# A change to a kernel

A Trainium2 kernel in Tile for eight cores. Each change is traced through the code before it is run; then its result is given, and at the end why.

## The inputs

From the reference program:

~~~python
kernel_name = 'mk_decoder_preln_d1_seqx_r2_706232'
~~~

The reference program's inputs, by name, type and shape, before any split over the cores:

~~~text
x: bfloat16 [1, 4096, 512]
ctx_1024: bfloat16 [1, 3202, 512]
L0_attn_qk_w: bfloat16 [512, 1024]
L0_attn_qk_b: bfloat16 [1024]
L0_attn_lepe_w: bfloat16 [3, 512, 512]
L0_attn_lepe_b: bfloat16 [512]
L0_xattn_Wk: bfloat16 [512, 512]
L0_xattn_Wv: bfloat16 [512, 512]
L0_xattn_bv: bfloat16 [512]
L0_xattn_Wq: bfloat16 [512, 512]
L0_xattn_bq: bfloat16 [512]
L0_xattn_Wo: bfloat16 [512, 512]
L0_xattn_bo: bfloat16 [512]
L0_ffn_w1: bfloat16 [2048, 512]
L0_ffn_b1: bfloat16 [2048]
L0_ffn_w2: bfloat16 [512, 2048]
L0_ffn_b2: bfloat16 [512]
~~~

## The kernel

This version passes the check below.

~~~python
import numpy as np
import concourse.bass as bass
import concourse.tile as tile
from concourse import mybir
from concourse.libnrt import PhysicalAddress, get_dma_mask_from_physical, logical_to_physical_core_id
BF = mybir.dt.bfloat16
I32 = mybir.dt.int32
F32 = mybir.dt.float32
AF = mybir.ActivationFunctionType
OP = mybir.AluOpType
AX = mybir.AxisListType
W8 = ("core_a", "core_b", "hbm")
N, D, H, KC = 4096, 512, 2048, 3202
R = N // 8
KT = 25
def input_shard_spec():
    return {
        "x": (None, W8, None),
        "L0_ffn_w1": (W8, None),
        "L0_ffn_w2": (W8, None),
        "L0_xattn_Wk": (None, W8),
        "L0_xattn_Wo": (W8, None),
    }
def _bf(a):
    import ml_dtypes
    return np.ascontiguousarray(a).astype(ml_dtypes.bfloat16)
def _tables():
    j = np.arange(256, dtype=np.float64)
    theta = (1.0 / np.float32(10000.0) ** (j.astype(np.float32) / np.float32(256))).astype(np.float32)
    ang = (np.arange(N, dtype=np.float32)[:, None] * theta[None, :]).astype(np.float64)
    cs = np.stack([np.cos(ang), np.sin(ang)], 0)
    rk = cs.reshape(2, 8, 4, 128, 256).transpose(1, 3, 0, 2, 4)
    rq = cs.reshape(2, 8, 512, 2, 128).transpose(1, 4, 0, 3, 2)
    return _bf(rk.reshape(8, 128, 2048)), _bf(rq.reshape(8, 128, 2048))
def kernel(tc, ins, outs):
    nc = tc.nc
    out = outs[0][:]
    ins = {k: v[:] for k, v in ins.items()}
    x = ins["x"][0]
    ctx = ins["ctx_1024"][0]
    qk_w, qk_b = ins["L0_attn_qk_w"], ins["L0_attn_qk_b"]
    lepe_w, lepe_b = ins["L0_attn_lepe_w"], ins["L0_attn_lepe_b"]
    Wk, Wv, bv = ins["L0_xattn_Wk"], ins["L0_xattn_Wv"], ins["L0_xattn_bv"]
    Wq, bq = ins["L0_xattn_Wq"], ins["L0_xattn_bq"]
    Wo, bo = ins["L0_xattn_Wo"], ins["L0_xattn_bo"]
    w1, b1, w2, b2 = (ins["L0_ffn_" + k] for k in ("w1", "b1", "w2", "b2"))
    rk_np, rq_np = _tables()
    rk_d = nc.inline_tensor(rk_np, name="rope_rows")
    rq_d = nc.inline_tensor(rq_np, name="rope_cols")
    id_d = nc.inline_tensor(_bf(np.eye(128)), name="ident_bf")
    hm = np.zeros((8, 128, 2, 8), np.float32)
    for r in range(8):
        for s_, q in enumerate((r - 1, r + 1)):
            if 0 <= q < 8:
                hm[r, :, s_, q] = 1.0
    hm_d = nc.inline_tensor(_bf(hm.reshape(8, 128, 16)), name="halo_mask")
    hs = np.zeros((128, 4, 8), np.float32)
    for p in range(128):
        for tl in range(4):
            hs[p, tl, (tl % 2) * 4 + p // 32] = 1.0 / N
    hs_d = nc.inline_tensor(hs.reshape(128, 32), name="head_sel")
    GR = [list(range(8))]
    GELU = "gelu_and_others"
    import contextlib
    with contextlib.ExitStack() as es:
        sb = es.enter_context(tc.sbuf_pool(name="sb", bufs=1))
        wk = es.enter_context(tc.sbuf_pool(name="wk", bufs=2))
        ps = es.enter_context(tc.psum_pool(name="ps", bufs=1))
        def T(shape, dt, name, **kw):
            return sb.tile(shape, dt, name=name, tag=kw.pop("tag", name), **kw)
        def P(shape, dt, tag, bufs):
            return ps.tile(shape, dt, name=tag, tag=tag, bufs=bufs)
        pid = nc.sync.partition_id()
        xt = T([128, 4, D], BF, "xt")
        ident = T([128, 128], BF, "ident")
        nc.scalar.preload_act_table_set("natural_log_exp_and_others")
        kbr = T([128, D], BF, "kbr")
        qkw = T([128, 4, 1024], BF, "qkw")
        def load_k(eng, c):
            eng.dma_start(out=qkw[:, c:c + 2, 512:1024],
                          in_=qk_w[c * 128:c * 128 + 256, 512:1024].rearrange("(c p) n -> p c n", p=128))
        def load_x(t):
            nc.sync.dma_start(out=xt[:, t, :], in_=x[t * 128:t * 128 + 128, :])
        for t in range(4):
            load_x(t)
        nc.scalar.dma_start(out=ident[:], in_=id_d[:, :])
        nc.gpsimd.dma_start(out=kbr[0:128:32, :], in_=qk_b[512:1024].unsqueeze(0).to_broadcast([4, D]))
        load_k(nc.scalar, 0)
        load_k(nc.scalar, 2)
        vec = T([28, 128], BF, "vec")
        for e in range(2):
            nc.sync.dma_start(
                out=vec[24 + 2 * e:26 + 2 * e, :],
                in_=qk_b[0:512].rearrange("(t p e) -> e t p", p=128, e=2)[e])
        rk = T([128, 2, 4, 256], BF, "rk")
        rq = T([128, 2, 2, 512], BF, "rq")
        nc.sync.dma_start(out=rk[:].rearrange("p a t j -> p (a t j)"), in_=rk_d[bass.ds(pid, 1), :, :].rearrange("o p f -> (o p) f"))
        nc.sync.dma_start(out=qkw[:, :, 0:512], in_=qk_w[:, 0:512].rearrange("(c p) n -> p c n", p=128))
        nc.gpsimd.dma_start(out=vec[0:16, :], in_=b1.rearrange("(t p) -> t p", p=128))
        nc.gpsimd.dma_start(out=vec[16:20, :], in_=bq.rearrange("(t p) -> t p", p=128))
        nc.gpsimd.dma_start(out=vec[20:24, :], in_=bv.rearrange("(t p) -> t p", p=128))
        lbB = T([128, D], BF, "lbB")
        nc.sync.dma_start(out=lbB[:], in_=lepe_b.unsqueeze(0).to_broadcast([128, D]))
        Wq_s = T([128, 4, D], BF, "Wq_s")
        Wv_s = T([128, 4, D], BF, "Wv_s")
        nc.sync.dma_start(out=Wq_s[:], in_=Wq.rearrange("(c p) n -> p c n", p=128))
        Wk_s = T([128, 4, 64], BF, "Wk_s")
        nc.sync.dma_start(out=Wk_s[:], in_=Wk.rearrange("(c p) n -> p c n", p=128))
        Wo_s = T([64, D], BF, "Wo_s")
        nc.sync.dma_start(out=Wo_s[:], in_=Wo[:, :])
        nc.sync.dma_start(out=Wv_s[:], in_=Wv.rearrange("(c p) n -> p c n", p=128))
        csh = T([100, 4, D], BF, "csh")
        nc.sync.dma_start(out=csh[:], in_=ctx[bass.ds(pid * 400, 400), :].rearrange("(j p) d -> p j d", p=100))
        lw = T([128, 3, 4, D], BF, "lw")
        for i in (1, 2, 0):
            nc.sync.dma_start(out=lw[:, i], in_=lepe_w[i].rearrange("(c p) n -> p c n", p=128))
            if i == 1:
                nc.sync.dma_start(out=rq[:].rearrange("p a t n -> p (a t n)"),
                                  in_=rq_d[bass.ds(pid, 1), :, :].rearrange("o p f -> (o p) f"))
        hmask = T([128, 2, 8], BF, "hmask")
        nc.sync.dma_start(out=hmask[:].rearrange("p s r -> p (s r)"), in_=hm_d[bass.ds(pid, 1), :, :].rearrange("o p f -> (o p) f"))
        hsel = T([128, 4, 8], F32, "hsel")
        nc.sync.dma_start(out=hsel[:].rearrange("p a b -> p (a b)"), in_=hs_d[:, :])
        ctNt = T([98, D], BF, "ctNt")
        for g in range(4):
            nc.sync.dma_start(out=ctNt[32 * g:32 * g + 2, :], in_=ctx[3200:3202, :])
        w1_s = T([128, 2, D], BF, "w1_s")
        w2_s = T([64, H], BF, "w2_s")
        eps = T([128, 1], F32, "eps")
        nc.vector.memset(eps[:], 1e-5)
        mhalf = T([128, 1], F32, "mhalf")
        nc.vector.memset(mhalf[:], -0.5)
        mone = T([128, 1], F32, "mone")
        nc.vector.memset(mone[:], -1.0)
        ones_b = T([128, 128], BF, "ones_b")
        nc.vector.memset(ones_b[:], 1.0)
        shA = T([128, 258], BF, "shA")
        shL = T([128, 2], F32, "shL")
        shM = T([128, 4, 64], BF, "shM")
        gM = T([128, 4, 512], BF, "gM")
        gA = T([128, 8, 258], BF, "gA")
        gL = T([128, 8, 2], F32, "gL")
        shKV = T([128, 268], BF, "shKV")
        gKV = T([128, 8, 268], BF, "gKV")
        shB = T([128, 4, 400], BF, "shB")
        gB = T([128, 4, 3200], BF, "gB")
        shC = T([128, 4, 256], BF, "shC")
        gC = T([128, 8, 4, 256], BF, "gC")
        shD = T([128, 16, 64], BF, "shD")
        def gather(cc, dst, src, sem, pat):
            inc = cc.remote_dma_broadcast_einops(dst[:], src[:], remote_sem=sem, repeat=pat)
            cc.wait_inc(sem, inc, acquire=[dst[:]])
        def ln_stats(src, np_, nm, pool=False):
            st = wk.tile([np_, 6], F32, name=nm + "st", tag="st", bufs=4)
            nc.vector.bn_stats(out=st[:], in_=src)
            mv = wk.tile([np_, 2], F32, name=nm + "mv", tag="mv", bufs=4)
            nc.vector.bn_aggr(out=mv[:], in_=st[:])
            rs = wk.tile([np_, 1], F32, name=nm + "rs", tag="rs", bufs=4)
            lg = wk.tile([np_, 1], F32, name=nm + "lg", tag="lg", bufs=4)
            if pool:
                nc.gpsimd.tensor_add(out=lg[:], in0=mv[:, 1:2], in1=eps[0:np_, :])
                nc.gpsimd.tensor_tensor(out=rs[:], in0=lg[:], in1=mhalf[0:np_, :], op=OP.pow)
            else:
                nc.scalar.activation(out=lg[:], in_=mv[:, 1:2], func=AF.Ln, bias=eps[0:np_, :])
                nc.scalar.activation(out=rs[:], in_=lg[:], func=AF.Exp, scale=-0.5)
            return mv, rs
        def layer_norm(src, dst, np_, nm, pool=False):
            mv, rs = ln_stats(src, np_, nm, pool)
            nc.vector.tensor_scalar(out=dst, in0=src, scalar1=mv[:, 0:1], scalar2=rs[:, 0:1],
                                    op0=OP.subtract, op1=OP.mult)
        es.enter_context(tc.manual_schedule(engines={mybir.EngineType.PE, mybir.EngineType.DVE, mybir.EngineType.Activation,
                                                      mybir.EngineType.Pool}))
        first = contextlib.ExitStack()
        cc = first.enter_context(tc.collective(replica_groups=GR, shared_outs=[t[:] for t in (gM, gA, gKV, gB)], sems=4))
        sM, sA, sKV, sB = cc.sems
        xn = T([128, 4, D], BF, "xn")
        xnT = T([128, 4, 514], BF, "xnT")
        kk = T([128, 4, 2, 256], BF, "kk")
        scr = T([128, 12, 4, 256], BF, "scr", tag="ctN")
        ra = scr[:, 0:4]
        ek, rk_, eq, rq_ = (scr[:, 4 + 2 * i:6 + 2 * i].rearrange("p a b j -> p (a b j)").rearrange("p (t n) -> p t n", t=4)
                            for i in range(4))
        krp = T([128, 4, 512], BF, "krp")
        pw = P([128, D], F32, "s", 2)
        def spin(n):
            for _ in range(n):
                nc.tensor.matmul(pw[:], lhsT=ones_b[:], rhs=ones_b[:, 0:1].to_broadcast([128, D]), start=True, stop=True)
        spin(9)
        pks = [P([128, D], F32, "acc", 4) for _ in range(4)]
        def kbias(t):
            nc.tensor.matmul(pks[t][:], lhsT=ones_b[32 * t:32 * t + 1, :], rhs=kbr[32 * t:32 * t + 1, :], start=True, stop=False)
        sts, mvs1, rss = {}, {}, {}
        def bn(key, src, np_):
            sts[key] = wk.tile([np_, 6], F32, name="ln1st", tag="st", bufs=4)
            nc.vector.bn_stats(out=sts[key][:], in_=src)
        def aggr(key, np_):
            mvs1[key] = wk.tile([np_, 2], F32, name="ln1mv", tag="mv", bufs=4)
            nc.vector.bn_aggr(out=mvs1[key][:], in_=sts[key][:])
        def rstd(key, np_):
            rss[key] = wk.tile([np_, 1], F32, name="ln1rs", tag="rs", bufs=4)
            lg = wk.tile([np_, 1], F32, name="ln1lg", tag="lg", bufs=4)
            nc.scalar.activation(out=lg[:], in_=mvs1[key][:, 1:2], func=AF.Ln, bias=eps[0:np_, :])
            nc.scalar.activation(out=rss[key][:], in_=lg[:], func=AF.Exp, scale=-0.5)
        def norm(t):
            nc.vector.tensor_scalar(out=xn[:, t, :], in0=xt[:, t, :], scalar1=mvs1[t][:, 0:1], scalar2=rss[t][:],
                                    op0=OP.subtract, op1=OP.mult)
        def x_tp(t):
            tp = P([128, 4, 128], BF, "t", 2)
            for c in range(4):
                nc.tensor.transpose(tp[:, c, :], xn[:, t, c * 128:(c + 1) * 128], ident[:])
            nc.scalar.copy(out=xnT[:, :, 1 + t * 128:1 + t * 128 + 128], in_=tp[:])
        kes = {}
        def kmm(t, c0=0, c1=4):
            for c in range(c0, c1):
                nc.tensor.matmul(pks[t][:], lhsT=xnT[:, c, 1 + t * 128:129 + t * 128], rhs=qkw[:, c, 512:1024],
                                 start=False, stop=(c == 3))
        def kexp(t):
            pke = pks[t][:].rearrange("p (j e) -> p e j", e=2)
            kes[t] = tuple(v[:, t].rearrange("p (e j) -> p e j", e=2) for v in (ek, rk_))
            nc.scalar.activation(out=kes[t][0], in_=pke, func=AF.Exp)
        def krelu(t):
            nc.scalar.activation(out=kes[t][1], in_=pks[t][:].rearrange("p (j e) -> p e j", e=2), func=AF.Relu)
        def kmin(t):
            nc.vector.tensor_scalar(out=kes[t][0], in0=kes[t][0], scalar1=1.0, scalar2=None, op0=OP.min)
        def kadd(t):
            nc.vector.tensor_add(out=kk[:, t, :, :], in0=kes[t][1], in1=kes[t][0])
        def rp(i, ts, eng):
            a, b = ((0, 0), (1, 1), (0, 1), (1, 0))[i]
            eng.tensor_mul(out=ra[:, i, ts], in0=kk[:, ts, a, :], in1=rk[:, b, ts, :])
        def rp_sub(ts):
            nc.vector.tensor_sub(out=krp[:, ts, 0:256], in0=ra[:, 0, ts], in1=ra[:, 1, ts])
        def rp_add(ts):
            nc.vector.tensor_add(out=krp[:, ts, 256:512], in0=ra[:, 2, ts], in1=ra[:, 3, ts])
        V, G = nc.vector, nc.gpsimd
        TS = [slice(t, t + 1) for t in range(4)]
        def rps(t):
            rp(1, TS[t], G)
            rp(0, TS[t], V)
            rp(3, TS[t], V)
            rp(2, TS[t], G if t < 3 else V)
        def rpa(t):
            rp_sub(TS[t])
            rp_add(TS[t])
        vecT = T([128, 28], F32, "vecT")
        vecTb = T([128, 28], BF, "vecTb")
        bn(0, xt[:, 0, :], 128)
        aggr(0, 128)
        rstd(0, 128)
        bn(1, xt[:, 1, :], 128)
        aggr(1, 128)
        rstd(1, 128)
        norm(0)
        x_tp(0)
        for t in range(4):
            kbias(t)
        norm(1)
        x_tp(1)
        kmm(0)
        bn(2, xt[:, 2, :], 128)
        aggr(2, 128)
        rstd(2, 128)
        bn(3, xt[:, 3, :], 128)
        aggr(3, 128)
        rstd(3, 128)
        norm(2)
        kexp(0)
        kmm(1, 0, 2)
        x_tp(2)
        kmm(1, 2, 4)
        norm(3)
        krelu(0)
        x_tp(3)
        nc.gpsimd.tensor_copy(out=shKV[:, 260:264], in_=xnT[:, :, 512])
        nc.gpsimd.tensor_copy(out=shKV[:, 264:268], in_=xnT[:, :, 1])
        kexp(1)
        krelu(1)
        kmm(2)
        tp = P([128, 28], BF, "t", 2)
        nc.tensor.transpose(tp[:], vec[:], ident[0:28, 0:28])
        kmm(3)
        kmin(0)
        kadd(0)
        kexp(2)
        krelu(2)
        kmin(1)
        rps(0)
        kadd(1)
        kexp(3)
        krelu(3)
        nc.vector.tensor_copy(out=vecT[:], in_=tp[:])
        nc.vector.tensor_copy(out=vecTb[:], in_=tp[:])
        rpa(0)
        kmin(2)
        rps(1)
        kadd(2)
        rpa(1)
        kmin(3)
        rps(2)
        kadd(3)
        rpa(2)
        rps(3)
        rpa(3)
        qT = T([128, 2, 2, R], BF, "qT")
        pqs = {}
        def qmm(bi):
            e, tl = divmod(bi, 2)
            pqs[bi] = P([128, R], F32, "acc", 4)
            for c in range(4):
                w = qkw[:, c, tl * 256:tl * 256 + 256].rearrange("p (j e) -> p e j", e=2)[:, e, :]
                nc.tensor.matmul(pqs[bi][:], lhsT=w, rhs=xnT[:, c, 1:513], start=(c == 0), stop=(c == 3))
        def qexp(bi):
            qe, qr = eq[:, bi], rq_[:, bi]
            nc.scalar.activation(out=qe, in_=pqs[bi][:], func=AF.Exp, bias=vecT[:, 24 + bi:25 + bi])
            nc.scalar.activation(out=qr, in_=pqs[bi][:], func=AF.Relu, bias=vecT[:, 24 + bi:25 + bi])
        def qsum(bi):
            e, tl = divmod(bi, 2)
            qe, qr = eq[:, bi], rq_[:, bi]
            nc.vector.tensor_scalar(out=qe, in0=qe, scalar1=1.0, scalar2=None, op0=OP.min)
            nc.vector.tensor_add(out=qT[:, e, tl, :], in0=qr, in1=qe)
        xl = T([128, 4, D], F32, "xl")
        kvB = T([128, 4, 64], BF, "kvB")
        for t in range(2):
            nc.gpsimd.tensor_add(out=xl[:, t, :], in0=xt[:, t, :], in1=lbB[:])
        qmm(0)
        qmm(1)
        qexp(0)
        pM = P([128, 4, 64], F32, "s", 2)
        for c in range(4):
            for e in range(4):
                nc.tensor.matmul(pM[:, c, :], lhsT=Wq_s[:, e, c * 128:c * 128 + 128], rhs=Wk_s[:, e, :],
                                 start=(e == 0), stop=(e == 3))
        nc.scalar.copy(out=shM[:], in_=pM[:])
        tp = P([128, 4, 64], BF, "t", 2)
        for c in range(4):
            nc.tensor.transpose(tp[:, c, :], Wo_s[:, c * 128:c * 128 + 128], ident[0:64, 0:64])
        WoT = T([128, 4, 64], BF, "WoT")
        nc.scalar.copy(out=WoT[:], in_=tp[:])
        qexp(1)
        qmm(2)
        pU = P([128, 4 * 64 + 2], F32, "s", 2)
        for c in range(4):
            for f in range(4):
                nc.tensor.matmul(pU[:, c * 64:c * 64 + 64], lhsT=Wv_s[:, f, c * 128:c * 128 + 128], rhs=WoT[:, f, :],
                                 start=(f == 0), stop=(f == 3))
        for i, w in enumerate((Wk_s, WoT)):
            for o in (0, 64):
                for e in range(4):
                    v = 16 + 4 * i + e
                    nc.tensor.matmul(pU[o:o + 64, 256 + i:257 + i], lhsT=w[:, e, :], rhs=vecTb[:, v:v + 1],
                                     start=(e == 0), stop=(e == 3))
        qexp(2)
        pkv = P([128, 260], F32, "s", 2)
        for hp in range(4):
            for t in range(4):
                for o in (0, 64):
                    nc.tensor.matmul(pkv[o:o + 64, hp * 64:hp * 64 + 64], lhsT=krp[:, t, hp * 128 + o:hp * 128 + o + 64],
                                     rhs=xn[:, t, hp * 128 + o:hp * 128 + o + 64], start=(t == 0), stop=(t == 3))
        for tl in range(4):
            for t in range(4):
                nc.tensor.matmul(pkv[:, 256 + tl:257 + tl], lhsT=kk[:, t, tl // 2, (tl % 2) * 128:(tl % 2) * 128 + 128],
                                 rhs=ones_b[:, 0:1], start=(t == 0), stop=(t == 3))
        qsum(0)
        nc.vector.tensor_copy(out=shKV[:, 0:260], in_=pkv[:])
        nc.scalar.copy(out=shA[:], in_=pU[:])
        gather(cc, gKV, shKV, sKV, "R p f -> S p R f")
        gather(cc, gM, shM, sM, "R p c f -> S p c (R f)")
        gather(cc, gA, shA, sA, "R p f -> S p R f")
        m_trig = cc.last_trigger
        qsum(1)
        qsum(2)
        qmm(3)
        qexp(3)
        qa = T([128, 4, R], BF, "qa", tag="krp")
        qb = T([128, 4, R], BF, "qb", tag="kk")
        nc.gpsimd.tensor_mul(out=qb[:, 2:4], in0=qT[:, 0], in1=rq[:, 1])
        nc.vector.tensor_mul(out=qa[:, 0:2], in0=qT[:, 0], in1=rq[:, 0])
        qsum(3)
        pcs = {}
        def conv(t, i0, i1):
            if i0 == 0:
                pcs[t] = P([128, D], F32, "acc", 4)
            pc = pcs[t]
            for i in range(i0, i1):
                tap, c = (1, 2, 0)[i // 4], i % 4
                nc.tensor.matmul(pc[:], lhsT=xnT[:, c, t * 128 + tap:t * 128 + tap + 128], rhs=lw[:, tap, c, :],
                                 start=(i == 0), stop=(i == 11))
        def conv_out(t):
            nc.vector.tensor_tensor(out=xl[:, t, :], in0=pcs[t][:], in1=xl[:, t, :], op=OP.add)
        def csh_tp(c):
            tp = P([128, 4, 100], BF, "t", 2)
            for j in range(4):
                nc.tensor.transpose(tp[:, j, :], csh[:, j, c * 128:c * 128 + 128], ident[0:100, 0:100])
            nc.scalar.copy(out=shB[:, c, :], in_=tp[:].rearrange("p j n -> p (j n)"))
        csh_tp(0)
        conv(0, 0, 2)
        csh_tp(1)
        conv(0, 2, 4)
        conv(0, 4, 6)
        csh_tp(2)
        conv(0, 6, 8)
        csh_tp(3)
        conv(1, 0, 12)
        qrT = T([128, 4, R], BF, "qrT", tag="csh")
        nc.gpsimd.tensor_mul(out=qa[:, 2:4], in0=qT[:, 1], in1=rq[:, 1])
        nc.vector.tensor_mul(out=qb[:, 0:2], in0=qT[:, 1], in1=rq[:, 0])
        gather(cc, gB, shB, sB, "R p c f -> S p c (R f)")
        nc.vector.tensor_add(out=qrT[:, 2:4, :], in0=qb[:, 0:2], in1=qb[:, 2:4])
        kv4 = scr[:, 0:2].rearrange("p a b j -> p (a b j)")[:, 0:1040].rearrange("p (r n) -> p r n", r=4)
        kvf = T([128, 2, 260], F32, "kvf", tag="kk")
        hp_ = T([128, 2, 4, 8], BF, "hp_")
        nc.vector.tensor_add(out=kv4, in0=gKV[:, 0:4, 0:260], in1=gKV[:, 4:8, 0:260])
        nc.vector.tensor_tensor(out=hp_[:], in0=gKV[:, :, 260:268].rearrange("p r (s c) -> p s c r", s=2),
                                in1=hmask[:].unsqueeze(2).to_broadcast([128, 2, 4, 8]), op=OP.mult)
        nc.vector.tensor_add(out=kvf[:], in0=kv4[:, 0:2], in1=kv4[:, 2:4])
        with nc.allow_low_precision("one term of each sum is not zero"):
            for s_, col in enumerate((0, 513)):
                nc.vector.tensor_reduce(out=xnT[:, :, col], in_=hp_[:, s_], axis=AX.X, op=OP.add)
        nc.vector.tensor_add(out=kvf[:, 0], in0=kvf[:, 0], in1=kvf[:, 1])
        kvs = kvf[:, 0, 0:256].rearrange("p (a b) -> p a b", a=4)
        kmB = T([128, 4, 8], BF, "kmB")
        nc.vector.tensor_tensor(out=kmB[:], in0=hsel[:], in1=kvf[:, 0, 256:260].unsqueeze(2).to_broadcast([128, 4, 8]),
                                op=OP.mult)
        nc.scalar.mul(out=kvB[:], in_=kvs, mul=1.0 / 64)
        for t in range(2, 4):
            nc.gpsimd.tensor_add(out=xl[:, t, :], in0=xt[:, t, :], in1=lbB[:])
        first.close()
        nc.vector.tensor_sub(out=qrT[:, 0:2, :], in0=qa[:, 0:2], in1=qa[:, 2:4])
        ctN = T([128, KT, D], BF, "ctN")
        boB = T([128, D], BF, "boB")
        b2B = T([128, D], BF, "b2B")
        def late_load(**kw):
            d = nc.sync.dma_start(**kw)
            tc.add_manual_dep(d.ins, m_trig.ins.name,
                              mybir.DependencyInfo(mybir.DependencyClass.Sync, mybir.DependencyReason.DATA),
                              reason="after the sends")
        late_load(out=w1_s[:], in_=w1.rearrange("(j p) d -> p j d", p=128))
        for q in range(5):
            late_load(out=ctN[:, 5 * q:5 * q + 5, :],
                      in_=ctx[640 * q:640 * q + 640, :].rearrange("(k p) d -> p k d", p=128))
        late_load(out=w2_s[:], in_=w2[:, :])
        late_load(out=boB[:], in_=bo.unsqueeze(0).to_broadcast([128, D]))
        late_load(out=b2B[:], in_=b2.unsqueeze(0).to_broadcast([128, D]))
        al1 = T([128, 2], F32, "al1")
        al2 = T([64, 1], F32, "al2")
        absb = T([128, 2 * D], BF, "absb", tag="krp")
        def w1_abs(j):
            nc.scalar.activation(out=absb[:, j * D:j * D + D], in_=w1_s[:, j, :], func=AF.Abs, scale=1.0 / D,
                                 accum_out=al1[:, j:j + 1])
        def w1_sign(j):
            nc.scalar.sign(out=w1_s[:, j], in_=w1_s[:, j])
            if j:
                nc.scalar.copy(out=shL[:], in_=al1[:])
        sgn = T([64, 2, H], BF, "sgn", tag="Wv_s")
        def w2_alpha():
            nc.vector.tensor_reduce(out=al2[:], in_=w2_s[:], axis=AX.X, op=OP.add, apply_absolute_value=True)
            nc.vector.tensor_scalar(out=al2[:], in0=al2[:], scalar1=1.0 / H, scalar2=None, op0=OP.mult)
        def w2_sign():
            for i, op in enumerate((OP.is_gt, OP.is_lt)):
                nc.vector.tensor_scalar(out=sgn[:, i, :], in0=w2_s[:], scalar1=0.0, scalar2=al2[:, 0:1], op0=op, op1=OP.mult)
            nc.vector.tensor_sub(out=w2_s[:], in0=sgn[:, 0, :], in1=sgn[:, 1, :])
        def w1_tp(c):
            tp = P([128, 2, 128], BF, "t", 2)
            for j in range(2):
                nc.tensor.transpose(tp[:, j, :], w1_s[:, j, c * 128:c * 128 + 128], ident[:])
            nc.scalar.copy(out=shC[:, c, :], in_=tp[:].rearrange("p j n -> p (j n)"))
        def w2_tp(g):
            tp = P([128, 8, 64], BF, "t", 2)
            for i in range(8):
                ht = 8 * g + i
                nc.tensor.transpose(tp[:, i, :], w2_s[:, ht * 128:ht * 128 + 128], ident[0:64, 0:64])
            nc.scalar.copy(out=shD[:, 8 * g:8 * g + 8, :], in_=tp[:])
        pz = P([128, 4, 8], F32, "t", 2)
        for t in range(4):
            for tl in range(4):
                nc.tensor.matmul(pz[:, t, :], lhsT=qT[:, tl // 2, tl % 2, t * 128:t * 128 + 128], rhs=kmB[:, tl, :],
                                 start=(tl == 0), stop=(tl == 3))
        zz = T([128, 4, 8], F32, "zz")
        nc.vector.tensor_scalar(out=zz[:], in0=pz[:], scalar1=1e-6, scalar2=None, op0=OP.add)
        nc.vector.reciprocal(out=zz[:], in_=zz[:])
        x1 = T([128, 4, D], F32, "x1")
        HR = 256
        x1T_ = T([128, 2, 4, HR], BF, "x1T", tag="xn")
        x1T = [x1T_[:, h] for h in range(2)]
        def attn_mm(tt, tag, bufs):
            pa = [P([128, 2, 4, 64], F32, tag, bufs) for _ in range(2)]
            for t in (2 * tt, 2 * tt + 1):
                for hp in range(4):
                    for s_ in range(2):
                        o = slice(64 * s_, 64 * s_ + 64)
                        nc.tensor.matmul(pa[s_][:, t % 2, hp, :], lhsT=qrT[o, hp, t * 128:t * 128 + 128],
                                         rhs=kvB[o, hp, :], start=True, stop=True)
            return pa
        def attn_mul(t):
            xv = x1[:, t, :].rearrange("p (h s e) -> p s h e", s=2, e=64)
            zv = zz[:, t, :].rearrange("p (h s) -> p s h", s=2)
            for s_ in range(2):
                nc.vector.tensor_tensor(out=xv[:, s_], in0=pas[t // 2][s_][:, t % 2],
                                        in1=zv[:, s_].unsqueeze(2).to_broadcast([128, 4, 64]), op=OP.mult)
        mvs = {}
        def attn_stats(ts):
            st = {}
            for t in ts:
                nc.vector.tensor_add(out=x1[:, t, :], in0=x1[:, t, :], in1=xl[:, t, :])
            for t in ts:
                st[t] = wk.tile([128, 6], F32, name="ln2st", tag="st", bufs=4)
                nc.vector.bn_stats(out=st[t][:], in_=x1[:, t, :])
            for t in ts:
                mvs[t] = wk.tile([128, 2], F32, name="ln2mv", tag="mv", bufs=4)
                nc.vector.bn_aggr(out=mvs[t][:], in_=st[t][:])
        def attn_norm(ts):
            rsv, xbv = {}, []
            for t in ts:
                lg = wk.tile([128, 1], F32, name="ln2lg", tag="lg", bufs=4)
                rsv[t] = wk.tile([128, 1], F32, name="ln2rs", tag="rs", bufs=4)
                nc.scalar.activation(out=lg[:], in_=mvs[t][:, 1:2], func=AF.Ln, bias=eps[:])
                nc.scalar.activation(out=rsv[t][:], in_=lg[:], func=AF.Exp, scale=-0.5)
            for t in ts:
                xb = wk.tile([128, D], BF, name="xb", tag="xb")
                nc.vector.tensor_scalar(out=xb[:], in0=x1[:, t, :], scalar1=mvs[t][:, 0:1], scalar2=rsv[t][:, 0:1],
                                        op0=OP.subtract, op1=OP.mult)
                xbv.append(xb)
            return xbv
        def attn_tp(t, xb):
            tp = P([128, 4, 128], BF, "t", 2)
            for c in range(4):
                nc.tensor.transpose(tp[:, c, :], xb[:, c * 128:c * 128 + 128], ident[:])
            nc.scalar.copy(out=x1T[t // 2][:, :, (t % 2) * 128:(t % 2) * 128 + 128], in_=tp[:])
        pas = [attn_mm(0, "s", 2)]
        conv(0, 8, 12)
        conv_out(1)
        attn_mul(0)
        attn_mul(1)
        conv_out(0)
        attn_stats((0, 1))
        xbs = attn_norm((0, 1))
        conv(2, 0, 12)
        conv_out(2)
        ctTt = T([128, 4, 98], BF, "ctTt")
        nc.gpsimd.memset(ctTt[:], 0.0)
        tp = P([128, 4, 2], BF, "t", 2)
        for c in range(4):
            nc.tensor.transpose(tp[:, c, :], ctNt[0:2, c * 128:c * 128 + 128], ident[0:2, 0:2])
        for g in range(4):
            nc.scalar.copy(out=ctTt[:, :, 32 * g:32 * g + 2], in_=tp[:])
        conv(3, 0, 8)
        attn_tp(0, xbs[0])
        conv(3, 8, 9)
        attn_tp(1, xbs[1])
        conv(3, 9, 12)
        conv_out(3)
        cq = T([128, 4], F32, "cq")
        gA2 = gA[:, :, 256].rearrange("p (t s) -> p s t", s=2)
        for s_ in range(2):
            nc.scalar.copy(out=cq[s_ * 64:s_ * 64 + 64, :], in_=gA2[s_ * 64:s_ * 64 + 64, s_, :])
        gU = gA[:, :, 0:256].rearrange("p r (c n) -> p r c n", c=4)
        bvo = T([128, D], F32, "bvo", tag="kk")
        SC = 1.0 / float(np.sqrt(512.0))
        qpT_ = T([128, 2] + [4, HR], BF, "qpT", tag="rk")
        qpT = [qpT_[:, h] for h in range(2)]
        prb = [[T([128, 8, 2, HR], BF, f"pr{h}a", tag=("lw", "qkw")[h]), T([128, 5, 2, HR], BF, f"pr{h}b")] for h in range(2)]
        lsum_ = T([128, 2, 2, HR], F32, "lsum", tag="Wq_s")
        lsum = [lsum_[:, h] for h in range(2)]
        rl = T([128, 4], F32, "rl")
        lok = T([128, 4], BF, "lok")
        co_ = T([128, 2] + [4, HR], BF, "co", tag="Wv_s")
        co = [co_[:, h] for h in range(2)]
        x2 = T([128, 4, D], F32, "x2", tag="xl")
        x2T_ = T([128, 2] + [4, HR], BF, "x2T", tag="xnT")
        x2T = [x2T_[:, h] for h in range(2)]
        def qproj(h):
            for tl in range(4):
                pq = P([128, HR], F32, "st"[tl % 2], 2)
                for c in range(4):
                    nc.tensor.matmul(pq[:], lhsT=gM[:, c, tl * 128:tl * 128 + 128], rhs=x1T[h][:, c, :],
                                     start=(c == 0), stop=(c == 3))
                nc.scalar.activation(out=qpT[h][:, tl, :], in_=pq[:], func=AF.Identity, bias=cq[:, tl:tl + 1])
        def pr(h, kp):
            return prb[h][0][:, kp] if kp < 8 else prb[h][1][:, kp - 8]
        def keys(kt):
            return 128 if kt < KT else 98
        def sums(h):
            hl = wk.tile([128, 2, HR], BF, name="hl", tag="xb")
            nc.vector.tensor_add(out=lsum[h][:, 0], in0=lsum[h][:, 0], in1=lsum[h][:, 1])
            nc.vector.tensor_copy(out=hl[:, 0], in_=lsum[h][:, 0])
            nc.vector.tensor_sub(out=hl[:, 1], in0=lsum[h][:, 0], in1=hl[:, 0])
            pl = P([128, 2], F32, "t", 2)
            for t in range(2):
                for i in range(2):
                    nc.tensor.matmul(pl[:, t:t + 1], lhsT=hl[:, i, t * 128:t * 128 + 128], rhs=ones_b[:, 0:1],
                                     start=(i == 0), stop=(i == 1))
            hs_ = slice(2 * h, 2 * h + 2)
            nc.vector.tensor_scalar(out=lok[:, hs_], in0=pl[:], scalar1=1e-16, scalar2=None, op0=OP.is_gt)
            nc.vector.scalar_tensor_tensor(out=lok[:, hs_], in0=pl[:], scalar=1e24, in1=lok[:, hs_],
                                           op0=OP.is_lt, op1=OP.mult)
            nc.vector.reciprocal(out=rl[:, hs_], in_=pl[:])
        def cross(h, inject, tail=None):
            lag = 4 + 2 * h
            tail = tail or {}
            pv = [P([128, HR], F32, "acc", 4) for _ in range(4)]
            def pv_mm(kp):
                for kt in (2 * kp, 2 * kp + 1):
                    for dt in range(4):
                        ps_ = slice(0, 128) if kt < KT else slice(32 * dt, 32 * dt + 2)
                        l = ctN[:, kt, dt * 128:dt * 128 + 128] if kt < KT else ctNt[ps_, dt * 128:dt * 128 + 128]
                        nc.tensor.matmul(pv[dt][:], lhsT=l, rhs=pr(h, kp)[ps_, kt % 2, :], start=(kt == 0), stop=(kt == KT))
            for kp in range(13):
                sp = P([128, 2, HR], F32, "s", 2)
                for kt in (2 * kp, 2 * kp + 1):
                    kn = keys(kt)
                    for c in range(4):
                        l = gB[:, c, kt * 128:kt * 128 + 128] if kt < KT else ctTt[:, c, :]
                        nc.tensor.matmul(sp[0:kn, kt % 2, :], lhsT=l, rhs=qpT[h][:, c, :], start=(c == 0), stop=(c == 3))
                p = pr(h, kp)
                if kp < 12:
                    nc.scalar.activation(out=p, in_=sp[:], func=AF.Exp, scale=SC)
                    if kp == 0:
                        nc.vector.tensor_copy(out=lsum[h], in_=p)
                    else:
                        nc.vector.tensor_add(out=lsum[h], in0=lsum[h], in1=p)
                else:
                    nc.scalar.activation(out=p[:, 0], in_=sp[:, 0], func=AF.Exp, scale=SC)
                    nc.scalar.activation(out=p[0:98, 1], in_=sp[0:98, 1], func=AF.Exp, scale=SC)
                    nc.vector.tensor_add(out=lsum[h][:, 0], in0=lsum[h][:, 0], in1=p[:, 0])
                    nc.vector.tensor_add(out=lsum[h][0:2, 1], in0=lsum[h][0:2, 1], in1=p[0:2, 1])
                if kp >= lag:
                    pv_mm(kp - lag)
                if kp in inject:
                    inject[kp]()
            for i in range(lag):
                if i == 2:
                    sums(h)
                pv_mm(13 - lag + i)
                if i in tail:
                    tail[i]()
            return pv
        def co_out(h, pv):
            for dt in range(4):
                eng = nc.scalar.copy if dt % 2 else nc.vector.tensor_copy
                eng(out=co[h][:, dt, :], in_=pv[dt][:])
        def oproj_mm(t, tag="s", bufs=2):
            h, o = t // 2, (t % 2) * 128
            pu = P([128, 8, 64], F32, tag, bufs)
            for c in range(4):
                nc.tensor.matmul(pu[:], lhsT=co[h][:, c, o:o + 128], rhs=gU[:, :, c, :], start=(c == 0), stop=(c == 3))
            nc.vector.scalar_tensor_tensor(out=x2[:, t, :], in0=pu[:].rearrange("p r n -> p (r n)"), scalar=rl[:, t:t + 1],
                                           in1=x1[:, t, :], op0=OP.mult, op1=OP.add)
            xb = wk.tile([128, D], BF, name="xb", tag="xb")
            layer_norm(x2[:, t, :], xb[:], 128, f"ln3_{t}", pool=True)
            nc.gpsimd.tensor_add(out=x2[:, t, :], in0=x2[:, t, :], in1=b2B[:])
            return xb
        def oproj_tp(t, xb):
            h, o = t // 2, (t % 2) * 128
            tp = P([128, 4, 128], BF, *(("t", 2) if t < 2 else ("acc", 4)))
            for c in range(4):
                nc.tensor.transpose(tp[:, c, :], xb[:, c * 128:c * 128 + 128], ident[:])
            nc.vector.tensor_copy(out=x2T[h][:, :, o:o + 128], in_=tp[:])
        dg = T([64, 8, 64], BF, "dg", tag="Wo_s")
        def diag_bvo():
            nc.vector.tensor_tensor(out=dg[:], in0=ident[0:64, 0:64].unsqueeze(1).to_broadcast([64, 8, 64]),
                                    in1=gA[0:64, :, 257:258].to_broadcast([64, 8, 64]), op=OP.mult)
        def add_bvo():
            pbv = P([128, 8, 64], F32, "t", 2)
            nc.tensor.matmul(pbv[:], lhsT=ones_b[0:64, :], rhs=dg[:], start=True, stop=True)
            nc.vector.tensor_tensor(out=bvo[:], in0=pbv[:].rearrange("p r n -> p (r n)"), in1=boB[:], op=OP.add)
            for t in range(4):
                nc.gpsimd.tensor_add(out=x1[:, t, :], in0=x1[:, t, :], in1=bvo[:])
        def send_c():
            with tc.collective(replica_groups=GR, shared_outs=[gC[:], gL[:]], sems=2) as cc:
                gather(cc, gC, shC, cc.sems[0], "R p c f -> S p R c f")
                gather(cc, gL, shL, cc.sems[1], "R p f -> S p R f")
        late = {}
        def later(key, fn):
            late[key] = fn()
        qproj(0)
        pas += [attn_mm(1, "acc", 4)]
        attn_mul(2)
        attn_mul(3)
        def steps(*fns):
            return lambda: [f() for f in fns]
        flag = T([1, 1], I32, "flag")
        flf = T([1, 1], F32, "flf")
        def count_good():
            pfl = P([1, 4], F32, "t", 2)
            nc.tensor.matmul(pfl[:], lhsT=ones_b[:, 0:1], rhs=lok[:], start=True, stop=True)
            nc.vector.tensor_reduce(out=flf[:], in_=pfl[:], axis=AX.X, op=OP.add)
            nc.vector.tensor_copy(out=flag[:], in_=flf[:])
        pv0 = cross(0, {1: lambda: attn_stats((2, 3)), 3: lambda: xbs.extend(attn_norm((2, 3))), 4: w2_alpha,
                        5: steps(lambda: attn_tp(2, xbs[2]), lambda: w1_abs(0)),
                        6: steps(lambda: attn_tp(3, xbs[3]), lambda: w1_abs(1)),
                        7: steps(lambda: w1_sign(0), diag_bvo), 8: steps(lambda: w1_sign(1), add_bvo),
                        9: steps(lambda: w1_tp(0), w2_sign), 10: lambda: w1_tp(1), 11: lambda: qproj(1), 12: lambda: w1_tp(2)})
        co_out(0, pv0)
        pv1 = cross(1, {1: lambda: later(0, lambda: oproj_mm(0, "t")), 2: lambda: later(1, lambda: oproj_mm(1, "t")),
                        3: steps(lambda: w1_tp(3), send_c), 6: lambda: oproj_tp(0, late[0]), 7: lambda: oproj_tp(1, late[1]),
                        8: lambda: w2_tp(0), 9: lambda: w2_tp(1)},
                    {2: steps(count_good, lambda: nc.scalar.preload_act_table_set(GELU))})
        obt = T([128, 4, D], BF, "obt", tag="rq")
        hTt = [T([128, 16, HR], BF, f"hT{h}", tag=("lw", "qkw")[h]) for h in range(2)]
        def ffn1(h, inject):
            for ht in range(16):
                r, j = divmod(ht, 2)
                ph = P([128, HR], F32, "st"[ht % 2], 2)
                for c in range(4):
                    nc.tensor.matmul(ph[:], lhsT=gC[:, r, c, j * 128:j * 128 + 128], rhs=x2T[h][:, c, :],
                                     start=(c == 0), stop=(c == 3))
                nc.scalar.activation(out=hTt[h][:, ht, :], in_=ph[:], func=AF.Gelu,
                                     scale=gL[:, r, j:j + 1], bias=vecT[:, ht:ht + 1])
                if ht in inject:
                    inject[ht]()
        def guarded():
            m_ = T([128, 4], F32, "m_")
            l_ = T([128, 4], F32, "l_")
            ac = T([128, 4, D], F32, "ac", tag="ctN")
            nc.vector.memset(m_[:], -3e38)
            nc.vector.memset(l_[:], 0.0)
            nc.vector.memset(ac[:], 0.0)
            ct2 = T([128, 2, D], BF, "ct2", tag="pr1b")
            ct, ctT = ct2[:, 0], ct2[:, 1].rearrange("p (c k) -> p c k", c=4)
            def block(ctile, ctt, kn):
                for t in range(4):
                    h, o = t // 2, (t % 2) * 128
                    sp = P([128, 128], F32, "s", 2)
                    for c in range(4):
                        nc.tensor.matmul(sp[:, 0:kn], lhsT=qpT[h][:, c, o:o + 128], rhs=ctt[:, c, 0:kn],
                                         start=(c == 0), stop=(c == 3))
                    mx = wk.tile([128, 4], F32, name="mx", tag="mx")
                    nc.vector.tensor_reduce(out=mx[:, 0:1], in_=sp[:, 0:kn], axis=AX.X, op=OP.max)
                    nc.vector.tensor_max(mx[:, 1:2], mx[:, 0:1], m_[:, t:t + 1])
                    nc.vector.tensor_scalar(out=mx[:, 2:3], in0=mx[:, 1:2], scalar1=-SC, scalar2=None, op0=OP.mult)
                    nc.scalar.activation(out=mx[:, 3:4], in_=m_[:, t:t + 1], func=AF.Exp, scale=SC, bias=mx[:, 2:3])
                    nc.vector.tensor_copy(out=m_[:, t:t + 1], in_=mx[:, 1:2])
                    pe = wk.tile([128, 128], BF, name="pe", tag="pe")
                    rs = wk.tile([128, 1], F32, name="prs", tag="prs")
                    nc.scalar.activation(out=pe[:, 0:kn], in_=sp[:, 0:kn], func=AF.Exp, scale=SC, bias=mx[:, 2:3],
                                         accum_out=rs[:])
                    nc.vector.scalar_tensor_tensor(out=l_[:, t:t + 1], in0=l_[:, t:t + 1], scalar=mx[:, 3:4],
                                                   in1=rs[:], op0=OP.mult, op1=OP.add)
                    tp = P([128, 128], BF, "t", 2)
                    nc.tensor.transpose(tp[0:kn, :], pe[:, 0:kn], ident[:])
                    pT = wk.tile([128, 128], BF, name="pT", tag="pT")
                    nc.vector.tensor_copy(out=pT[0:kn, :], in_=tp[0:kn, :])
                    pv = P([128, D], F32, "t", 2)
                    nc.tensor.matmul(pv[:], lhsT=pT[0:kn, :], rhs=ctile[0:kn, :], start=True, stop=True)
                    nc.vector.scalar_tensor_tensor(out=ac[:, t, :], in0=ac[:, t, :], scalar=mx[:, 3:4],
                                                   in1=pv[:], op0=OP.mult, op1=OP.add)
            block(ctNt, ctTt, 2)
            with tc.For_i(0, KT * 128, 128) as i:
                nc.sync.dma_start(out=ct, in_=ctx[bass.ds(i, 128), :])
                tp = P([128, 4, 128], BF, "t", 2)
                for c in range(4):
                    nc.tensor.transpose(tp[:, c, :], ct[:, c * 128:c * 128 + 128], ident[:])
                nc.vector.tensor_copy(out=ctT, in_=tp[:])
                block(ct, ctT, 128)
            nc.vector.reciprocal(out=l_[:], in_=l_[:])
            nc.vector.memset(rl[:], 1.0)
            for t in range(4):
                h, o = t // 2, (t % 2) * 128
                xb = wk.tile([128, D], BF, name="xb", tag="xb")
                nc.vector.tensor_scalar(out=xb[:], in0=ac[:, t, :], scalar1=l_[:, t:t + 1], scalar2=None, op0=OP.mult)
                tp = P([128, 4, 128], BF, "t", 2)
                for c in range(4):
                    if h:
                        nc.tensor.matmul(pv1[c][:, o:o + 128], lhsT=xb[:, c * 128:c * 128 + 128], rhs=ident[:], start=True, stop=True)
                    else:
                        nc.tensor.transpose(tp[:, c, :], xb[:, c * 128:c * 128 + 128], ident[:])
                if h == 0:
                    nc.vector.tensor_copy(out=co[h][:, :, o:o + 128], in_=tp[:])
            for t in range(2):
                oproj_tp(t, oproj_mm(t))
            nc.scalar.preload_act_table_set(GELU)
        good = nc.values_load(flag[0:1, 0:1], min_val=0, max_val=512,
                              skip_runtime_bounds_check_because="a count of 512 zeros and ones")
        with tc.If(good != 512):
            guarded()
        co_out(1, pv1)
        big = T([128, 12288], BF, "big", tag="gB")
        gD = big[:, 0:8192].rearrange("p (r h n) -> p r h n", r=8, h=16)
        evB = big[:, 8192:12288].rearrange("p (e r n) -> p e r n", e=2, r=8)
        with tc.collective(replica_groups=GR, shared_outs=[gD], sems=1) as cc:
            gather(cc, gD, shD, cc.sems[0], "R p c f -> S p R c f")
        ffn1(0, {3: lambda: later(2, lambda: oproj_mm(2, "acc", 4)), 4: lambda: later(3, lambda: oproj_mm(3, "acc", 4)),
                 12: lambda: oproj_tp(2, late[2]), 14: lambda: oproj_tp(3, late[3])})
        def to_root(cc, sem, dst, src):
            for arm in tc.SwitchCoreId([mybir.EngineType.Pool], n=128):
                rank = arm.logical % 8
                phys = [logical_to_physical_core_id(arm.logical - rank + i, arm.node_id_4) % 128 for i in range(8)]
                masks = [get_dma_mask_from_physical(q, phys[0]) for q in phys]
                if rank == 0:
                    cc.wait_entry_barrier(synchronizes=[dst])
                    cc.wait_inc(sem, sum(m.bit_count() for m in masks[1:]), acquire=[dst])
                    continue
                root = PhysicalAddress.from_phys(phys[0], node_id=arm.node_id_4)
                cc.remote_dma(dst[:, rank], src, remote_sem=sem, pid=root.pnc, routing_id=root.rid,
                              dma_engine_mask=masks[rank])
        evA = T([128, 2, 8, D], BF, "evA", tag="ctN")
        evC = T([128, 2, 8, 256], BF, "evC", tag="pr0b")
        with tc.collective(replica_groups=GR, shared_outs=[evA[:], evC[:], evB], sems=6) as cc:
            pieces = [(0, 0, D, evA[:, 0]), (1, 0, D, evA[:, 1]), (2, 0, 256, evC[:, 0]), (2, 256, 256, evC[:, 1]), (3, 0, 256, evB[:, 0]), (3, 256, 256, evB[:, 1])]
            for i, (t, n0, nn, ev) in enumerate(pieces):
                h, o = t // 2, (t % 2) * 128
                if i == 2:
                    ffn1(1, {})
                po_ = P([128, 8, 64], F32, "acc", 4)
                po = po_[:, 0:nn // 64]
                for ht in range(16):
                    nc.tensor.matmul(po, lhsT=hTt[h][:, ht, o:o + 128], rhs=gD[:, n0 // 64:(n0 + nn) // 64, ht, :],
                                     start=(ht == 0), stop=(ht == 15))
                ob = obt[:, t, n0:n0 + nn]
                nc.vector.tensor_tensor(out=ob, in0=po.rearrange("p r n -> p (r n)"), in1=x2[:, t, n0:n0 + nn], op=OP.add)
                to_root(cc, cc.sems[i], ev, ob)
                ov = out[0].rearrange("(r t p) d -> t p r d", r=8, p=128)[t][:, :, n0:n0 + nn]
                with tc.If(pid == 0):
                    nc.sync.dma_start(out=ov[:, 0], in_=ob)
                    nc.sync.dma_start(out=ov[:, 1:8], in_=ev[:, 1:8])
~~~

## The check

Each version is built for the chip and then run in the instruction-level simulator with its race detector on. The run must end, and the outputs must be finite and agree with the reference within bounds. A version can fail by a data race, a semaphore race, a deadlock, NaN or inf, wrong values, a read of memory that it has not written, or a refusal by the build. The simulator fills memory that was never written with NaN and refuses most reads of bytes that still belong to an earlier tile. Tile gives a tile its slot at its first write; tiles of one tag take their slots in the order in which the code first writes them, while other ready work may be reordered; a deadlock over slots is found when the kernel is built.

## Change 1, to the kernel above

~~~diff
--- before.py
+++ after.py
@@ -112,11 +112,11 @@
         csh = T([100, 4, D], BF, "csh")
         nc.sync.dma_start(out=csh[:], in_=ctx[bass.ds(pid * 400, 400), :].rearrange("(j p) d -> p j d", p=100))
         lw = T([128, 3, 4, D], BF, "lw")
-        for i in (1, 2, 0):
-            nc.sync.dma_start(out=lw[:, i], in_=lepe_w[i].rearrange("(c p) n -> p c n", p=128))
-            if i == 1:
-                nc.sync.dma_start(out=rq[:].rearrange("p a t n -> p (a t n)"),
-                                  in_=rq_d[bass.ds(pid, 1), :, :].rearrange("o p f -> (o p) f"))
+        def load_lw(i):
+            return nc.sync.dma_start(out=lw[:, i], in_=lepe_w[i].rearrange("(c p) n -> p c n", p=128))
+        load_lw(1)
+        load_lw(2)
+        nc.sync.dma_start(out=rq[:].rearrange("p a t n -> p (a t n)"), in_=rq_d[bass.ds(pid, 1), :, :].rearrange("o p f -> (o p) f"))
         hmask = T([128, 2, 8], BF, "hmask")
         nc.sync.dma_start(out=hmask[:].rearrange("p s r -> p (s r)"), in_=hm_d[bass.ds(pid, 1), :, :].rearrange("o p f -> (o p) f"))
         hsel = T([128, 4, 8], F32, "hsel")
@@ -360,7 +360,11 @@
                 nc.tensor.matmul(pkv[:, 256 + tl:257 + tl], lhsT=kk[:, t, tl // 2, (tl % 2) * 128:(tl % 2) * 128 + 128],
                                  rhs=ones_b[:, 0:1], start=(t == 0), stop=(t == 3))
         qsum(0)
-        nc.vector.tensor_copy(out=shKV[:, 0:260], in_=pkv[:])
+        kv_copy = nc.vector.tensor_copy(out=shKV[:, 0:260], in_=pkv[:])
+        def after(d, other, why):
+            tc.add_manual_dep(d.ins, other.ins.name,
+                              mybir.DependencyInfo(mybir.DependencyClass.Sync, mybir.DependencyReason.DATA), reason=why)
+        after(load_lw(0), kv_copy, "behind k^T v on the DMA queues")
         nc.scalar.copy(out=shA[:], in_=pU[:])
         gather(cc, gKV, shKV, sKV, "R p f -> S p R f")
         gather(cc, gM, shM, sM, "R p c f -> S p c (R f)")
@@ -404,7 +408,6 @@
         nc.gpsimd.tensor_mul(out=qa[:, 2:4], in0=qT[:, 1], in1=rq[:, 1])
         nc.vector.tensor_mul(out=qb[:, 0:2], in0=qT[:, 1], in1=rq[:, 0])
         gather(cc, gB, shB, sB, "R p c f -> S p c (R f)")
-        nc.vector.tensor_add(out=qrT[:, 2:4, :], in0=qb[:, 0:2], in1=qb[:, 2:4])
         kv4 = scr[:, 0:2].rearrange("p a b j -> p (a b j)")[:, 0:1040].rearrange("p (r n) -> p r n", r=4)
         kvf = T([128, 2, 260], F32, "kvf", tag="kk")
         hp_ = T([128, 2, 4, 8], BF, "hp_")
@@ -417,6 +420,7 @@
                 nc.vector.tensor_reduce(out=xnT[:, :, col], in_=hp_[:, s_], axis=AX.X, op=OP.add)
         nc.vector.tensor_add(out=kvf[:, 0], in0=kvf[:, 0], in1=kvf[:, 1])
         kvs = kvf[:, 0, 0:256].rearrange("p (a b) -> p a b", a=4)
+        nc.vector.tensor_add(out=qrT[:, 2:4, :], in0=qb[:, 0:2], in1=qb[:, 2:4])
         kmB = T([128, 4, 8], BF, "kmB")
         nc.vector.tensor_tensor(out=kmB[:], in0=hsel[:], in1=kvf[:, 0, 256:260].unsqueeze(2).to_broadcast([128, 4, 8]),
                                 op=OP.mult)
@@ -429,10 +433,7 @@
         boB = T([128, D], BF, "boB")
         b2B = T([128, D], BF, "b2B")
         def late_load(**kw):
-            d = nc.sync.dma_start(**kw)
-            tc.add_manual_dep(d.ins, m_trig.ins.name,
-                              mybir.DependencyInfo(mybir.DependencyClass.Sync, mybir.DependencyReason.DATA),
-                              reason="after the sends")
+            after(nc.sync.dma_start(**kw), m_trig, "after the sends")
         late_load(out=w1_s[:], in_=w1.rearrange("(j p) d -> p j d", p=128))
         for q in range(5):
             late_load(out=ctN[:, 5 * q:5 * q + 5, :],
~~~

### Trace

1. Hunks in order.
 - Hunk 1: the `lw` loads become a helper. `load_lw(1)` and `load_lw(2)` stay in place, tap 0 leaves, and the `rq` load now follows tap 2.
 - Hunk 2: the DVE copy into `shKV[:, 0:260]` is named `kv_copy`. `after` adds a Sync edge, and `after(load_lw(0), kv_copy, ...)` issues the tap 0 load here.
 - Hunk 3: the DVE add `qrT[:, 2:4, :] = qb[:, 0:2] + qb[:, 2:4]` leaves its place after the `gB` gather.
 - Hunk 4: the same add reappears after the `kvf[:, 0]` sum and the `kvs` view. Tags touched: `csh` (qrT) and `kk` (qb, kvf).
 - Hunk 5: `late_load` calls `after(..., m_trig, ...)` instead of spelling out the edge.

2. Hunk 1: is every third of `lw` written before it is read, and `rq` before its readers? `lw` is `[128, 3, 4, D]`; indices 1 and 2 are written early and index 0 in hunk 2. `conv` takes `tap, c = (1, 2, 0)[i // 4], i % 4`, so i = 0 reads tap 1, i = 4 reads tap 2, i = 8 to 11 read tap 0. The first trip needing tap 0 in code order is `conv(1, 0, 12)` at i = 8, after `csh_tp(3)`. The hunk 2 load precedes it in the text, so the tracked read-after-write makes that matmul wait. `conv(0, 0, 2)` up to `conv(0, 6, 8)` need only taps 1 and 2. The first `rq` reader, the GpSimd `qb[:, 2:4]` multiply, comes far below its load. Nothing is unwritten.

3. Hunk 2: can the new edge close a circle? The SP load waits for `kv_copy`, a DVE instruction. `kv_copy` needs `pkv`, which needs `krp`, `xn`, `kk` and `ones_b`; none depends on tap 0. The `qsum(0)` in front of it needs `qexp(0)`, hence `qmm(0)` and `vecT`. `vecT` comes from `vec`, loaded early on the SP and GpSimd queues. Behind the tap 0 load on SP stand `late_load` calls, which already wait for `m_trig`, a trigger traced after `kv_copy`. The `lw` slot passes later to `pr0a`, first written in `cross(0)`, after all four conv groups. The edge runs forward only.

4. Names: `after` is defined before both uses, `load_lw` returns the instruction object, and `d.ins` is the attribute the old code used on the same kind of object. `kv_copy.ins.name` matches `m_trig.ins.name` in form. Hunk 5 makes the same edge for the same loads.

5. Hunks 3 and 4, operands: the moved add has bf16 SBUF inputs and output, all starting at partition 0, so the Vector engine takes it as before. `qrT` takes the `csh` slot at its first write. Its earlier tile's readers are the `csh_tp` transposes on PE, all traced before. The other half, `qrT[:, 0:2, :]`, is written after `first.close()`, and `attn_mm` reads both halves later still. On that side the move is harmless.

6. What else does the move cross? Four pieces of DVE work now stand ahead of the add: the `kv4` add, the `hp_` product, `nc.vector.tensor_add(out=kvf[:], in0=kv4[:, 0:2], in1=kv4[:, 2:4])`, the two `tensor_reduce` trips, and the `kvf[:, 0]` sum (five counting the reductions). One of them is the first write of a tile, `kvf = T([128, 2, 260], F32, "kvf", tag="kk")`. The question is whose slot that write takes.

7. The tag `kk` by hand. `sb` has `bufs=1` and `T` passes no other count, so the tag owns one slot.
 - Tile 1: `kk`, 4 x 2 x 256 x 2 = 4096 bytes per partition, last read by the `pkv` column-sum matmuls.
 - Tile 2: `qb = T([128, 4, R], BF, "qb", tag="kk")`, 4 x 512 x 2 = 4096 bytes, first written by the GpSimd multiply into `qb[:, 2:4]`.
 - Tile 3: `kvf`, 2 x 260 x 4 = 2080 bytes, first written by the add of step 6.
 - Tile 4: `bvo`, much later in `add_bvo`.
 Tile 3 gets the slot only when tile 2 is released, and the release depends on every accessor of `qb`. Those are the GpSimd write of `qb[:, 2:4]`, the DVE write of `qb[:, 0:2]`, and the moved add, its only reader.

8. In the passing version the reader stands before `kvf`'s first write: DVE writes `qb[:, 0:2]`, adds into `qrT`, then writes `kvf`. The release has all its accessors behind it. After the change DVE order is: `qb[:, 0:2]` multiply, `kv4` add, `hp_`, `kvf` first write, two reductions, `kvf[:, 0]` sum, `qrT` add. The `kvf` write waits for the release of `qb`, the release waits for the `qrT` add, and that add is behind the `kvf` write on the same engine.

9. Can the circle be broken by reordering? The add's own data is ready early, so a free scheduler could lift it above `kvf`. But DVE is named in `tc.manual_schedule(engines={... PE, ... DVE, ... Activation, ... Pool})`, entered before this code, so its listed order is the one written. The body of `manual_schedule` is not printed; its name and the hand-laid order of the DVE stream speak for fixed order. The Trainium skill's page on the PSUM buffer gives the Vector engine's queue as strict FIFO, so the hardware would not pass the add ahead of the blocked write either.

10. Could the two tiles sit apart? Only with a second buffer, and neither `T` call carries `bufs`. The tile `qb` is not redeclared, so the moved add really reads tile 2. Reuse without a release would be a stale read, but slot waits come from the release, so the stop comes before any such read.

11. Weighing: taps, names and late loads close. The circle in steps 7 to 9 exists on every run with fixed DVE order and is met while slots are handed out at build, before any value is computed. The forecast is a deadlock over the single `kk` slot between `kvf`'s first write and the last read of `qb`; the remaining doubt is whether the builder may lift the ready add.

Verdict before the run: it deadlocks (chance of passing: 4 in 100).

### Result

The version deadlocked.

~~~text
concourse.bass_interp.DeadlockException: Deadlock detected!
Tile kvf_540 (needed by I-544, InstTensorTensor from kernel.py::417) is waiting for a slot of tag 'kk' of pool 'sb' (bufs=1); all of that tag's slots are held by qb_484.
Tile ctN_555 (needed by I-559, InstDMACopy from kernel.py::436) is waiting for a slot of tag 'ctN' (without tag= or offset=, a tile's tag is its name) of pool 'sb' (bufs=1); all of that tag's slots are held by scr_184.
If the tiles on a line above must be live at the same time, raise bufs= for their tag or give some of them another tag.
Core 0, ins I-545, InstTensorReduce from kernel.py::420 deadlocked waiting for instruction I-544, InstTensorTensor from kernel.py::417 to start in instruction I-545
Core 0, ins I-546, InstTensorReduce from kernel.py::420 deadlocked waiting for instruction I-545, InstTensorReduce from kernel.py::420 to start in instruction I-546
Core 0, ins I-547, InstTensorTensor from kernel.py::421 deadlocked waiting for instruction I-544, InstTensorTensor from kernel.py::417 to complete in instruction I-547
Core 0, ins I-547, InstTensorTensor from kernel.py::421 deadlocked waiting for instruction I-546, InstTensorReduce from kernel.py::420 to start in instruction I-547
Core 0, ins I-548, InstTensorTensor from kernel.py::423 deadlocked waiting for instruction I-547, InstTensorTensor from kernel.py::421 to start in instruction I-548
Core 0, ins I-550, InstTensorTensor from kernel.py::425 deadlocked waiting for instruction I-547, InstTensorTensor from kernel.py::421 to complete in instruction I-550
Core 0, ins I-550, InstTensorTensor from kernel.py::425 deadlocked waiting for instruction I-544, InstTensorTensor from kernel.py::417 to complete in instruction I-550
Core 0, ins I-550, InstTensorTensor from kernel.py::425 deadlocked waiting for instruction I-548, InstTensorTensor from kernel.py::423 to start in instruction I-550
[cut]
~~~

## Trying a fix

Step 8 found it: kvf_540 (I-544, line 417) awaits the slot of qb_484, whose last reader is I-548 at line 423, held behind I-547. kvf needs another slot; tag rk is free between the rope multiplies and qpT, and keeps the add where the change put it.

~~~diff
--- before.py
+++ after.py
@@ -410,5 +410,5 @@
         gather(cc, gB, shB, sB, "R p c f -> S p c (R f)")
         kv4 = scr[:, 0:2].rearrange("p a b j -> p (a b j)")[:, 0:1040].rearrange("p (r n) -> p r n", r=4)
-        kvf = T([128, 2, 260], F32, "kvf", tag="kk")
+        kvf = T([128, 2, 260], F32, "kvf", tag="rk")
         hp_ = T([128, 2, 4, 8], BF, "hp_")
         nc.vector.tensor_add(out=kv4, in0=gKV[:, 0:4, 0:260], in1=gKV[:, 4:8, 0:260])
~~~

The 2080 bytes of kvf fit the 4096 of rk, so the space total stays. All rope multiplies precede kvf, and its readers, kmB and kvB, precede the first write of qpT in qproj(0). qb then holds kk until the moved add, and bvo follows. scr is released for ctN_555. The tap 0 load waits for kv_copy; that it now stands inside the open collective is the small remaining risk. Chance of passing: 90 in 100.

The patched version passed the check.

The patched version passed, which confirms that the slot of `kk` was the fault; it was not run on a chip. The patch cures it and takes nothing back from the change. It ties `kvf` to the readers of `rk` before it and `qpT` to the readers of `kvf`, all of which stand earlier in the code. The pass covers the tap 0 load in the open collective only together with the rest; no run tested that hunk alone.

## Why change 1 failed

The deciding rule is that a tile gets its slot at its first write, and a single slot is freed only after every accessor of the tile that holds it. It comes from the check's text and from how Tile makes a tile's release depend on all its accessors. Before the change the add stood above the first write of `kvf`, so both tiles could share `kk` safely.

On a chip. The build stops while the instructions are being ordered, so no program exists and nothing reaches a chip.

The trace in hindsight. The forecast was right. Steps 7 and 8 decided it.

Step 6 is false in its count. "Four pieces of DVE work" and "five counting the reductions" should be six instructions: the `kv4` add, the `hp_` product, the `kvf` add, two reductions and the `kvf[:, 0]` sum. Its "One of them is the first write of a tile" is also short: `hp_` is first written there too, under its own tag, so nothing follows from that.

Step 9 rested on the unprinted body of `manual_schedule`. The result settles that doubt: the builder did not lift the ready add above the blocked write.

Step 10's "Only with a second buffer" holds only while both tiles keep the tag `kk`. Another tag also separates them, as the message suggests and the patched version shows.

To carry over. When an instruction is moved down in a manually scheduled engine stream, check whether it reads or writes a tile whose slot must pass to another tile that is first written among the instructions it now follows.
